# A change to a kernel

A Trainium2 kernel in Tile for eight cores. Each change is traced through the code before it is run; then its result is given, and at the end why.

## The inputs

From the reference program:

~~~python
kernel_name = 'mk_flamingo_gated_d1_seqx_r8_fe298c'
~~~

The reference program's inputs, by name, type and shape, before any split over the cores:

~~~text
x: bfloat16 [32, 56, 256]
ctx_2048: bfloat16 [32, 1500, 256]
g_xattn: bfloat16 [1]
g_ffn: bfloat16 [1]
L0_xattn_Wq: bfloat16 [256, 256]
L0_xattn_Wk: bfloat16 [256, 256]
L0_xattn_Wv: bfloat16 [256, 256]
L0_ffn_W_gate: bfloat16 [16, 256]
L0_ffn_W_qkv: bfloat16 [768, 256]
~~~

## The kernel

This version passes the check below.

~~~python
import concourse.bass as bass
import concourse.tile as tile
from concourse import mybir
BF = mybir.dt.bfloat16
F32 = mybir.dt.float32
U32 = mybir.dt.uint32
ACTF = mybir.ActivationFunctionType
ALU = mybir.AluOpType
AX = mybir.AxisListType
ENG = mybir.EngineType
NB = 4
NT = 56
D = 256
CT = 125
NCH = 12
NC = NB * NCH
GROUPS = [(4 * i, 4) for i in range(12)]
NG = len(GROUPS)
LOC = {}
for _g, (_a, _n) in enumerate(GROUPS):
    for _k in range(_n):
        LOC[_a + _k] = (_g, _k)
SC8 = 8 ** -0.5
SUM_LO, SUM_HI = 2.0 ** -60, 2.0 ** 60
GS = 18
def input_shard_spec():
    ax = ("core_a", "core_b", "hbm")
    return {"x": (ax, None, None), "ctx_2048": (ax, None, None)}
def kernel(tc, ins, outs):
    with tc.manual_schedule(engines={ENG.PE, ENG.Activation, ENG.DVE, ENG.Pool}):
        body(tc, ins, outs)
def body(tc, ins, outs):
    nc = tc.nc
    x, ctx = ins["x"], ins["ctx_2048"]
    out = outs[0]
    Wq, Wk, Wv = ins["L0_xattn_Wq"], ins["L0_xattn_Wk"], ins["L0_xattn_Wv"]
    Wg, Wqkv = ins["L0_ffn_W_gate"], ins["L0_ffn_W_qkv"]
    with (
        tc.sbuf_pool(name="const", bufs=1) as cp,
        tc.sbuf_pool(name="work", bufs=2) as wp,
        tc.psum_pool(name="ps_s", bufs=3) as psS,
        tc.psum_pool(name="ps_x", bufs=1) as psX,
        tc.psum_pool(name="ps_y", bufs=1) as psY,
    ):
        nc.scalar.preload_act_table_set("natural_log_exp_and_others")
        ident = cp.tile([128, 128], BF, name="ident")
        nc.gpsimd.memset(ident[:], 1.0)
        nc.gpsimd.affine_select(out=ident[:], in_=ident[:], pattern=[[-1, 128]], compare_op=ALU.is_equal,
                                fill=0.0, base=0, channel_multiplier=1)
        ctT = [cp.tile([128, 2, 512], BF, name=f"ctT{G}") for G in range(NG)]
        xx = cp.tile([128, 2, D], BF, name="xx")
        xt = [xx[:, p] for p in range(2)]
        w_r = cp.tile([128, 2, 2, D], BF, name="w_r")
        wq_n = cp.tile([128, 2, D], BF, name="wq_n")
        wkvT = cp.tile([128, 2, 4, 128], BF, name="wkvT")
        wqT = cp.tile([128, 2, 2, 128], BF, name="wqT")
        w2T = cp.tile([128, 2, 6, 128], BF, name="w2T")
        wgT = cp.tile([128, 2, 16], BF, name="wgT")
        gx = cp.tile([128, 2], BF, name="gx")
        nc.vector.memset(xx[:], 0.0)
        warm = cp.tile([128, 512], BF, name="warm")
        nc.vector.memset(warm[:], 0.0)
        x_v = x[:].rearrange("(p b) n d -> b n p d", b=2)
        ctx_f = ctx[:].rearrange("b n d -> (b n) d")
        c_s = [500 * G // 16 * 16 for G in range(NG)]
        def load_ctx(G):
            nc.sync.dma_start_transpose(out=ctT[G][:], in_=ctx_f[c_s[G]:c_s[G] + 512])
        nc.scalar.dma_start(out=xx[0:NT], in_=x_v[0])
        nc.scalar.dma_start(out=xx[64:64 + NT], in_=x_v[1])
        nc.scalar.dma_start(out=wq_n[:], in_=Wq[:].rearrange("(h i) c -> i h c", i=128))
        load_ctx(0)
        nc.sync.dma_start_transpose(out=w_r[:, 0], in_=Wk[:])
        nc.sync.dma_start_transpose(out=w_r[:, 1], in_=Wv[:])
        nc.gpsimd.dma_start(out=gx[:, 0:1], in_=ins["g_xattn"][:].unsqueeze(0).to_broadcast([128, 1]))
        nc.gpsimd.dma_start(out=gx[:, 1:2], in_=ins["g_ffn"][:].unsqueeze(0).to_broadcast([128, 1]))
        for G in range(1, NG):
            load_ctx(G)
        nc.sync.dma_start_transpose(out=w2T[:].rearrange("p c k n -> p c (k n)"), in_=Wqkv[:])
        nc.sync.dma_start_transpose(out=wgT[:], in_=Wg[:])
        eps6 = cp.tile([128, 1], F32, name="eps6")
        nc.vector.memset(eps6[:], 1e-6)
        eps5 = cp.tile([128, 1], F32, name="eps5")
        nc.vector.memset(eps5[:], 1e-5)
        bm4 = cp.tile([128, 2, 2], BF, name="bm4")
        bm16 = cp.tile([128, 8], BF, name="bm16")
        with nc.allow_low_precision(reason="exact 0/1 masks"):
            nc.vector.tensor_reduce(bm4[:], ident[:].rearrange("p (j g d i) -> p g i j d", j=4, g=2, i=2), AX.XY, ALU.add)
            nc.vector.tensor_reduce(bm16[:], ident[:].rearrange("p (a d) -> p a d", a=8), AX.X, ALU.add)
        kT = [cp.tile([128, 2, n, 128], BF, name=f"kT{g}") for g, (_, n) in enumerate(GROUPS)]
        kv = [cp.tile([CT, n, 32, GS], BF, name=f"kv{g}") for g, (_, n) in enumerate(GROUPS)]
        for g in range(NG):
            nc.vector.memset(kv[g][:, :, 16:32, 16:17], 1.0)
        NP = 5
        P = [cp.tile([128, 32, 64], BF, name=f"P{i}") for i in range(NP)]
        for t in P:
            nc.gpsimd.memset(t[:, :, NT:64], 0.0)
        for g in range(NG):
            nc.gpsimd.memset(kT[g][:, :, :, CT:128], 0.0)
        bm4f = cp.tile([128, 4, NT], BF, name="bm4f")
        nc.gpsimd.tensor_copy(bm4f[:], bm4[:].rearrange("p g i -> p (g i)").unsqueeze(2).to_broadcast([128, 4, NT]))
        bm16f = cp.tile([128, 8, NT], BF, name="bm16f")
        nc.gpsimd.tensor_copy(bm16f[:], bm16[:].unsqueeze(2).to_broadcast([128, 8, NT]))
        qbd = [cp.tile([128, 2, 4, NT], BF, name=f"qbd{b}") for b in range(NB)]
        att = [cp.tile([128, 32, 8], F32, name=f"att{p}") for p in range(2)]
        for p in range(2):
            nc.gpsimd.memset(att[p][:], 0.0)
        acc = [cp.tile([128, 16, 17], F32, name=f"acc{b}") for b in range(NB)]
        def S_(shape, dt, nm):
            return psS.tile(shape, dt, name=nm, tag="s")
        def X(shape, dt, nm):
            return psX.tile(shape, dt, name=nm, tag="x")
        def Y(shape, dt, nm):
            return psY.tile(shape, dt, name=nm, tag="y")
        def warm_up(ps, n):
            for _ in range(n):
                nc.tensor.matmul(ps[:], ident[:], warm[:], start=True, stop=True, skip_group_check=True)
        wps = Y([128, 512], F32, "warm")
        warm_up(wps, 6)
        def rsqrt_(dst, src, scale, epst, n, tag):
            t = wp.tile([128, n], F32, name="rs" + tag)
            p = src.shape[0]
            nc.scalar.activation(t[0:p], src, ACTF.Ln, bias=epst[0:p], scale=scale)
            nc.scalar.activation(dst, t[0:p], ACTF.Exp, scale=-0.5)
        def qpath(p, alloc, evac):
            st = wp.tile([128, 6], F32, name="stq")
            mv = wp.tile([128, 2], F32, name="mvq")
            nc.vector.bn_stats(st[:], xt[p])
            nc.vector.bn_aggr(mv[:], st[:])
            yield
            rstd = wp.tile([128, 1], F32, name="rstdq")
            rsqrt_(rstd[:], mv[:, 1:2], 1.0, eps5, 1, "lnq")
            if p == 1:
                yield
            h = wp.tile([128, D], BF, name="hq")
            nc.vector.tensor_scalar(h[:], xt[p], mv[:, 0:1], rstd[:], ALU.subtract, ALU.mult)
            yield
            ps = alloc([128, 2, 128], BF, "hT")
            for c in range(2):
                nc.tensor.transpose(ps[:, c, :], h[:, 128 * c:128 * c + 128], ident[:])
            hT = wp.tile([128, 2, 128], BF, name="hTq")
            evac(hT[:], ps[:])
            yield
            ps = alloc([128, 2, 8, 8, 2], F32, "qps")
            for c in range(2):
                nc.tensor.matmul(ps[:], hT[:, c, :], wqT[:, :, c], start=(c == 0), stop=(c == 1))
            q = wp.tile([128, 16, 8, 2], F32, name="q_f", bufs=1)
            sq = wp.tile([128, 16, 8, 2], F32, name="q_sq", bufs=1)
            pq = ps[:].rearrange("p h g d i -> p (h g) d i")
            if p == 0:
                nc.scalar.activation(sq[:], pq, ACTF.Square)
                nc.vector.tensor_copy(q[:], pq)
            else:
                nc.vector.tensor_copy(q[:], pq)
                nc.gpsimd.tensor_tensor(sq[:], q[:], q[:], ALU.mult)
                yield
            ss = wp.tile([128, 16, 2], F32, name="q_ss")
            nc.vector.tensor_reduce(ss[:], sq[:].rearrange("p g d i -> p g i d"), AX.X, ALU.add)
            yield
            r = wp.tile([128, 16, 2], F32, name="q_r")
            rsqrt_(r[:].rearrange("p g i -> p (g i)"), ss[:].rearrange("p g i -> p (g i)"), 0.125, eps6, 32, "q")
            yield
            qh = wp.tile([128, 16, 8, 2], BF, name="q_h")
            (nc.vector if p == 0 else nc.gpsimd).tensor_tensor(
                qh[:], q[:], r[:].unsqueeze(2).to_broadcast([128, 16, 8, 2]), ALU.mult)
            yield
            pt = alloc([128, 2, 128], BF, "qT")
            qf = qh[:].rearrange("p g d i -> p (g d i)")
            for c in range(2):
                nc.tensor.transpose(pt[:, c, :], qf[:, 128 * c:128 * c + 128], ident[:])
            qT = wp.tile([128, 2, 128], BF, name="qT_sb")
            evac(qT[:], pt[:])
            for b2 in range(2):
                b = 2 * p + b2
                for c in range(2):
                    nc.vector.tensor_tensor(
                        qbd[b][:, c], qT[:, c, 64 * b2:64 * b2 + NT].unsqueeze(1).to_broadcast([128, 4, NT]),
                        bm4f[:], ALU.mult)
                if b == 0:
                    yield
            yield
        rss, kns = {}, {}
        def ctk(u, c):
            G, k = LOC[u]
            o = 500 * G - c_s[G] + CT * k
            return ctT[G][:, c, o:o + CT]
        def kv_out(u):
            G, k = LOC[u]
            if G not in rss:
                rss[G] = wp.tile([CT, GROUPS[G][1], 16, 2], F32, name="kss", bufs=3)
            return G, k
        def st_KV(u, alloc=None, mode="pool"):
            G, k = kv_out(u)
            ps = (alloc or X)([128, 32, 16], F32, "kvp")
            for c in range(2):
                nc.tensor.matmul(ps[0:CT], ctk(u, c), wkvT[:, c], start=(c == 0), stop=(c == 1))
            kk = kv[G][:, k, 0:16, 0:16]
            sq = wp.tile([CT, 16, 8, 2], F32, name="ksq", bufs=2)
            if mode == "act":
                nc.scalar.activation(sq[:].rearrange("p g d i -> p g (d i)"), ps[0:CT, 0:16], ACTF.Square)
                nc.vector.tensor_copy(kk, ps[0:CT, 0:16])
                nc.vector.tensor_reduce(rss[G][:, k], sq[:].rearrange("p g d i -> p g i d"), AX.X, ALU.add)
                return lambda: nc.scalar.copy(kv[G][:, k, 16:32, 0:16], ps[0:CT, 16:32])
            if mode.startswith("evac"):
                nc.scalar.copy(kv[G][:, k, :, 0:16], ps[0:CT])
            else:
                nc.vector.tensor_copy(kv[G][:, k, :, 0:16], ps[0:CT])
            nc.gpsimd.tensor_tensor(sq[:].rearrange("p g d i -> p g (d i)"), kk, kk, ALU.mult)
            if mode.endswith("last"):
                return lambda: nc.vector.tensor_reduce(rss[G][:, k], sq[:].rearrange("p g d i -> p g i d"),
                                                       AX.X, ALU.add)
            t1 = wp.tile([CT, 16, 4, 2], F32, name="kt1", bufs=2)
            nc.gpsimd.tensor_tensor(t1[:], sq[:, :, 0:4], sq[:, :, 4:8], ALU.add)
            t2 = wp.tile([CT, 16, 2, 2], F32, name="kt2", bufs=2)
            nc.gpsimd.tensor_tensor(t2[:], t1[:, :, 0:2], t1[:, :, 2:4], ALU.add)
            nc.gpsimd.tensor_tensor(rss[G][:, k], t2[:, :, 0], t2[:, :, 1], ALU.add)
        def st_KV2(u, mode):
            G, k = kv_out(u)
            ps = S_([128, 2, 512], F32, "kvp2")
            for e in range(2):
                for c in range(2):
                    nc.tensor.matmul(ps[0:CT, e], ctk(u + e, c), wkvT[:, c], start=(c == 0), stop=(c == 1))
            sq = wp.tile([CT, 2, 16, 8, 2], F32, name="ksq2", bufs=2)
            pv = ps[0:CT].rearrange("p e (g d) -> p e g d", d=16)
            dst = kv[G][:, k:k + 2, :, 0:16]
            if mode == "act":
                nc.scalar.activation(sq[:].rearrange("p e g d i -> p e (g d i)"), ps[0:CT, :, 0:256], ACTF.Square)
            def evac():
                if u == 2:
                    nc.vector.tensor_copy(kv[G][:, k:k + 2, 0:16, 0:16], pv[:, :, 0:16])
                    nc.scalar.copy(kv[G][:, k:k + 2, 16:32, 0:16], pv[:, :, 16:32])
                else:
                    nc.scalar.copy(dst, pv)
                if mode == "pool":
                    kk = kv[G][:, k:k + 2, 0:16, 0:16]
                    nc.gpsimd.tensor_tensor(sq[:].rearrange("p e g d i -> p e g (d i)"), kk, kk, ALU.mult)
            def red():
                nc.vector.tensor_reduce(
                    rss[G][:, k:k + 2].rearrange("p e g i -> p (e g) i"), sq[:].rearrange("p e g d i -> p (e g) i d"),
                    AX.X, ALU.add)
            return evac, red
        rts = {}
        lns = {}
        def st_LN(G):
            n = GROUPS[G][1]
            lns[G] = wp.tile([CT, n * 32], F32, name="rsk")
            nc.scalar.activation(lns[G][:], rss[G][:].rearrange("p k g i -> p (k g i)"), ACTF.Ln, bias=eps6[0:CT],
                                 scale=0.125)
        def st_EX(G):
            rts[G] = wp.tile([CT, GROUPS[G][1], 16, 2], BF, name="kr_r", bufs=3)
            nc.scalar.activation(rts[G][:].rearrange("p k g i -> p (k g i)"), lns[G][:], ACTF.Exp, scale=-0.5)
        def st_LE(G):
            st_LN(G)
            st_EX(G)
        def st_mul(G):
            n = GROUPS[G][1]
            kn = wp.tile([CT, n, 16, 8, 2], BF, name="kn", bufs=2)
            kns[G] = kn
            for k in range(n):
                nc.vector.tensor_tensor(
                    kn[:, k], kv[G][:, k, 0:16, 0:16].rearrange("p g (d i) -> p g d i", i=2),
                    rts[G][:, k].unsqueeze(2).to_broadcast([CT, 16, 8, 2]), ALU.mult)
        def st_kT(G, alloc=None, evac=None):
            c0, n = GROUPS[G]
            ps = (alloc or Y)([128, 2, n, 128], BF, "kTp")
            for k in range(n):
                kf = kns[G][:, k].rearrange("p g d i -> p (g d i)")
                for h in range(2):
                    nc.tensor.transpose(ps[:, h, k, 0:CT], kf[:, 128 * h:128 * h + 128], ident[0:CT, 0:CT])
            (evac or nc.vector.tensor_copy)(kT[G][:, :, :, 0:CT], ps[:, :, :, 0:CT])
        pairs = {}
        def st_S(c):
            b = c // NCH
            pr = [psS.tile([128, 2, 512], F32, name="s", tag="s") for _ in range(2)]
            pairs[c] = pr
            for h in range(2):
                for j in range(4):
                    sl = slice(32 * j, 32 * j + 32)
                    nc.tensor.matmul(pr[j // 2][:, j % 2, 224 * h:224 * h + 224], kT[LOC[c][0]][sl, h, LOC[c][1]],
                                     qbd[b][sl, h].rearrange("p a n -> p (a n)"), start=(h == 0), stop=True,
                                     skip_group_check=True)
        def st_E(c, t):
            Pt = P[c % NP]
            nc.scalar.activation(
                Pt[:, 16 * t:16 * t + 16, 0:NT].rearrange("p (j s) n -> p j s n", j=2),
                pairs[c][t][:, :, 0:448].rearrange("p j (s n) -> p j s n", n=NT), ACTF.Exp, scale=SC8)
        def st_PV(c, n=2, alloc=None):
            b = c // NCH
            ps = (alloc or Y)([128, 16, 17], F32, "pv")
            first = True
            for cc in range(c, c + n):
                Pt = P[cc % NP]
                for j in range(4):
                    for h in range(2):
                        for g2 in range(2):
                            sidx = (j * 2 + h) * 2 + g2
                            gp = 8 * h + 2 * j + g2
                            nc.tensor.matmul(ps[:, gp], Pt[0:CT, 2 * sidx:2 * sidx + 2].rearrange("p a n -> p (a n)"),
                                             kv[LOC[cc][0]][:, LOC[cc][1], 16 + gp, 0:17], start=first,
                                             stop=(cc == c + n - 1),
                                             skip_group_check=True)
                            first = False
            if c % NCH == 0:
                nc.vector.tensor_copy(acc[b][:], ps[:])
            else:
                nc.vector.tensor_tensor(acc[b][:], ps[:], acc[b][:], ALU.add)
        def finish(b):
            p, b2 = b // 2, b % 2
            rec = wp.tile([128, 16], F32, name="rec")
            nc.vector.reciprocal(rec[:], acc[b][:, :, 16])
            av = att[p][:].rearrange("p (g two) d -> p g two d", two=2)
            for o in range(2):
                nc.vector.tensor_tensor(
                    av[64 * b2:64 * b2 + NT, :, o, :], acc[b][64 * o:64 * o + NT, :, 8 * o:8 * o + 8],
                    rec[64 * o:64 * o + NT].unsqueeze(2).to_broadcast([NT, 16, 8]), ALU.mult)
        tg = cp.tile([128, 2], F32, name="tg")
        cmask = cp.tile([128, 8, NT], BF, name="cmask")
        iota16 = cp.tile([128, 16], F32, name="iota16")
        ebuf = cp.tile([128, 16, 64], BF, name="ebuf")
        vbd = [cp.tile([128, 2, 17], BF, name=f"vbd{b2}") for b2 in range(2)]
        def gates():
            gs = cp.tile([128, 2], F32, name="gs")
            nc.gpsimd.tensor_scalar(gs[:], gx[:], 0.0, 2.0, ALU.is_ge, ALU.mult)
            nc.gpsimd.tensor_scalar(gs[:], gs[:], -1.0, None, ALU.add)
            ga = cp.tile([128, 2], F32, name="ga")
            nc.gpsimd.tensor_tensor(ga[:], gx[:], gs[:], ALU.mult)
            yield
            ge = cp.tile([128, 2], F32, name="ge")
            nc.scalar.activation(ge[:], ga[:], ACTF.Exp, scale=-2.0)
            gl = cp.tile([128, 2], F32, name="gl")
            nc.scalar.activation(gl[:], ge[:], ACTF.Ln, bias=1.0)
            gd = cp.tile([128, 2], F32, name="gd")
            nc.scalar.activation(gd[:], gl[:], ACTF.Exp, scale=-1.0)
            yield
            gn = cp.tile([128, 2], F32, name="gn")
            nc.gpsimd.tensor_scalar(gn[:], ge[:], -1.0, 1.0, ALU.mult, ALU.add)
            nc.gpsimd.tensor_tensor(gn[:], gn[:], gs[:], ALU.mult)
            nc.gpsimd.tensor_tensor(tg[:], gn[:], gd[:], ALU.mult)
            yield
        def ffn_memsets():
            nc.gpsimd.memset(cmask[:], 0.0)
            for b2 in range(2):
                sl = slice(64 * b2, 64 * b2 + 64)
                nc.gpsimd.affine_select(out=cmask[sl], in_=cmask[sl], pattern=[[0, 8], [-1, NT]],
                                        compare_op=ALU.is_ge, fill=-1e30, base=0, channel_multiplier=1)
            nc.gpsimd.iota(iota16[:], pattern=[[1, 16]], base=0, channel_multiplier=0,
                           allow_small_or_imprecise_dtypes=True)
            nc.gpsimd.memset(ebuf[:], 0.0)
            nc.gpsimd.memset(rmask[:], 0.0)
            for b2 in range(2):
                nc.gpsimd.memset(rmask[64 * b2:64 * b2 + NT], 1.0)
                nc.gpsimd.memset(vbd[b2][:], 0.0)
                for o in range(2):
                    nc.gpsimd.memset(vbd[b2][64 * o:64 * o + 64, o, 16:17], 1.0)
        def ffn(p, res):
            x1 = wp.tile([128, D], F32, name="x1")
            nc.vector.scalar_tensor_tensor(x1[:], att[p][:].rearrange("p h d -> p (h d)"), tg[:, 0:1], xt[p],
                                           ALU.mult, ALU.add)
            st = wp.tile([128, 6], F32, name="stf")
            mv = wp.tile([128, 2], F32, name="mvf")
            nc.vector.bn_stats(st[:], x1[:])
            nc.vector.bn_aggr(mv[:], st[:])
            yield
            rstd = wp.tile([128, 1], F32, name="rstdf")
            rsqrt_(rstd[:], mv[:, 1:2], 1.0, eps5, 1, "lnf")
            yield
            hb = wp.tile([128, D], BF, name="hf")
            nc.vector.tensor_scalar(hb[:], x1[:], mv[:, 0:1], rstd[:], ALU.subtract, ALU.mult)
            yield
            ps = X([128, 2, 128], BF, "hT")
            for c in range(2):
                nc.tensor.transpose(ps[:, c, :], hb[:, 128 * c:128 * c + 128], ident[:])
            hT = wp.tile([128, 2, 128], BF, name="hTf")
            nc.vector.tensor_copy(hT[:], ps[:])
            yield
            tail = p == 1
            AX_, AY_ = (S_, S_) if tail else (X, Y)
            if tail:
                pg = X([128, 16], F32, "pgate")
                pq = Y([128, 2, 128], F32, "pqT")
            pkv = AX_([128, 2, 16, 16], F32, "pkv")
            if tail:
                pas = [S_([128, 448], F32, "pa") for _ in range(2)]
            def mm_gate():
                for c in range(2):
                    nc.tensor.matmul(pg[:], hT[:, c], wgT[:, c], start=(c == 0), stop=(c == 1), skip_group_check=True)
            def mm_q():
                for h in range(2):
                    for c in range(2):
                        nc.tensor.matmul(pq[:, h], w2T[:, c, h], hT[:, c], start=(c == 0), stop=(c == 1),
                                         skip_group_check=True)
            def mm_kv(k0, k1):
                for c in range(2):
                    nc.tensor.matmul(pkv[:, k0:k1], hT[:, c], w2T[:, c, 2 + 2 * k0:2 + 2 * k1], start=(c == 0 and k0 == 0),
                                     stop=(c == 1), skip_group_check=True)
            def mm_mask(h):
                nc.tensor.matmul(pas[h][:], ident[:], cmask[:], start=True, stop=False, skip_group_check=True)
            if tail:
                mm_gate()
                mm_kv(0, 1)
                mm_q()
                mm_kv(1, 2)
                mm_mask(0)
                mm_mask(1)
            else:
                mm_kv(0, 2)
                yield
                pgq = Y([128, 272], F32, "pgq")
                pg, pq = pgq[:, 256:272], pgq[:, 0:256].rearrange("p (h n) -> p h n", h=2)
                mm_gate()
                mm_q()
            lg = wp.tile([128, 16], F32, name="lg")
            nc.vector.tensor_copy(lg[:], pg[:])
            mx = wp.tile([128, 8], F32, name="mx")
            nc.vector.max(mx[:], lg[:])
            mi = wp.tile([128, 8], U32, name="mi")
            nc.vector.max_index(mi[:], mx[:], lg[:])
            nmx = wp.tile([128, 1], F32, name="nmx")
            nc.vector.tensor_scalar(nmx[:], mx[:, 0:1], -1.0, None, ALU.mult)
            mif = wp.tile([128, 1], F32, name="mif")
            nc.vector.tensor_copy(mif[:], mi[:, 0:1])
            qTf = wp.tile([128, 2, 128], BF, name="qTf")
            if p == 0:
                nc.vector.tensor_copy(qTf[:], pq[:])
            else:
                nc.scalar.copy(qTf[:], pq[:])
            oh = wp.tile([128, 16], F32, name="oh")
            nc.vector.tensor_scalar(oh[:], iota16[:], mif[:], None, ALU.is_equal)
            tmp = wp.tile([128, 2, 16, 16], F32, name="ktmp", bufs=1)
            sel = wp.tile([128, 2, 16], F32, name="sel")
            def select(kq):
                nc.vector.tensor_tensor(tmp[:, kq], pkv[:, kq].rearrange("p h d -> p d h"),
                                        oh[:].unsqueeze(1).to_broadcast([128, 16, 16]), ALU.mult)
                nc.vector.tensor_reduce(sel[:, kq], tmp[:, kq], AX.X, ALU.add)
            select(0)
            krep = wp.tile([128, 8, 16], BF, name="krep")
            nc.vector.tensor_copy(krep[:], sel[:, 0:1, :].to_broadcast([128, 8, 16]))
            yield
            eg = wp.tile([128, 16], F32, name="eg")
            se = wp.tile([128, 1], F32, name="se")
            nc.scalar.activation(eg[:], lg[:], ACTF.Exp, bias=nmx[:], accum_out=se[:])
            yield
            pkT = Y([128, 128], BF, "pkT")
            nc.tensor.transpose(pkT[:], krep[:].rearrange("p a d -> p (a d)"), ident[:])
            kTs = wp.tile([128, 128], BF, name="kTs")
            nc.vector.tensor_copy(kTs[:], pkT[:])
            kbd = wp.tile([128, 2, 8, NT], BF, name="kbd", bufs=1)
            for b2 in range(2):
                nc.vector.tensor_tensor(
                    kbd[:, b2], kTs[:, 64 * b2:64 * b2 + NT].unsqueeze(1).to_broadcast([128, 8, NT]),
                    bm16f[:], ALU.mult)
            select(1)
            top1 = wp.tile([128, 1], F32, name="top1")
            nc.vector.reciprocal(top1[:], se[:])
            yield
            if not tail:
                pas = [alloc([128, 448], F32, "pa") for alloc in (X, Y)]
                mm_mask(0)
                mm_mask(1)
            for h in range(2):
                for b2 in range(2):
                    sl = slice(64 * b2, 64 * b2 + 64)
                    nc.tensor.matmul(pas[h][sl], qTf[:, h, sl], kbd[:, b2], start=False, stop=True,
                                     skip_group_check=True)
            for b2 in range(2):
                sl = slice(64 * b2, 64 * b2 + 64)
                for o in range(2):
                    nc.gpsimd.tensor_scalar(vbd[b2][64 * o:64 * o + 64, o, 0:16], sel[sl, 1], top1[sl], None, ALU.mult)
            am = wp.tile([128, 2, 8], F32, name="am")
            asb = wp.tile([128, 2, 8, NT], F32, name="asb", bufs=1)
            def soft(h):
                nc.scalar.activation(ebuf[:, 8 * h:8 * h + 8, 0:NT], asb[:, h], ACTF.Exp, scale=0.25)
            for h in range(2):
                pav = pas[h][:].rearrange("p (h k) -> p h k", k=NT)
                nc.vector.tensor_reduce(am[:, h], pav, AX.X, ALU.max)
                nc.vector.tensor_tensor(asb[:, h], pav, am[:, h].unsqueeze(2).to_broadcast([128, 8, NT]), ALU.subtract)
                if p == 1:
                    soft(h)
            yield
            if p == 0:
                soft(0)
                soft(1)
            yield
            ev = ebuf[:].rearrange("p (j two) k -> p j (two k)", two=2)
            eT = wp.tile([128, 8, 128], BF, name="eT", bufs=1)
            for h in range(2):
                if h == 0 or tail:
                    pe = (X, Y)[h]([128, 8, 128], BF, "pe")
                for j in range(4 * h, 4 * h + 4):
                    nc.tensor.transpose(pe[:, j], ev[:, j], ident[:])
                nc.vector.tensor_copy(eT[:, 4 * h:4 * h + 4], pe[:, 4 * h:4 * h + 4])
            yield
            py = (S_ if tail else Y)([128, 8, 34], F32, "py")
            for j in range(8):
                for b2 in range(2):
                    sl = slice(64 * b2, 64 * b2 + 64)
                    nc.tensor.matmul(py[sl, j], eT[:, j, sl], vbd[b2][:].rearrange("p o e -> p (o e)"),
                                     start=True, stop=True)
            pyv = py[:].rearrange("p j (o e) -> p (j o) e", o=2)
            ry = wp.tile([128, 16], F32, name="ry")
            nc.vector.reciprocal(ry[:], pyv[:, :, 16])
            yn = wp.tile([128, 16, 16], F32, name="yn")
            nc.vector.tensor_tensor(yn[:], pyv[:, :, 0:16], ry[:].unsqueeze(2).to_broadcast([128, 16, 16]), ALU.mult)
            xo = xos[:, p]
            nc.vector.scalar_tensor_tensor(xo, yn[:].rearrange("p h d -> p (h d)"), tg[:, 1:2], x1[:],
                                           ALU.mult, ALU.add)
            res[p] = xo
            yield
        oks = cp.tile([128, NB, 2, 16], BF, name="oks")
        rmask = cp.tile([128, 1], BF, name="rmask")
        cnt = cp.tile([1, 1], mybir.dt.int32, name="cnt")
        def check_rows(b):
            s = acc[b][:, :, 16]
            nc.gpsimd.tensor_scalar(oks[:, b, 0], s, SUM_LO, None, ALU.is_ge)
            nc.gpsimd.tensor_scalar(oks[:, b, 1], s, SUM_HI, None, ALU.is_le)
        def guard():
            ps = X([1, NB * 32], F32, "cnt")
            nc.tensor.matmul(ps[:], rmask[:], oks[:].rearrange("p b t g -> p (b t g)"), start=True, stop=True)
            nc.vector.tensor_reduce(cnt[:], ps[:], AX.X, ALU.min)
        def safe_attention():
            for b in range(NB):
                for gp in range(16):
                    h, j, g2 = gp // 8, (gp % 8) // 2, gp % 2
                    sl = slice(32 * j, 32 * j + 32)
                    lhs = qbd[b][sl, h, 2 * g2:2 * g2 + 2].rearrange("p a n -> p (a n)")
                    t = [S_([128, 2, 512], F32, "fs") for _ in range(2)]
                    for G in range(3):
                        nc.tensor.matmul(t[G // 2][0:2 * NT, G % 2], lhs,
                                         kT[3 * b + G][sl, h].rearrange("p k m -> p (k m)"), start=True, stop=True)
                    v = [t[i][0:2 * NT].rearrange("p e (k m) -> p e k m", m=128)[:, 0:2 - i, :, 0:CT] for i in range(2)]
                    mx = wp.tile([128, 3], F32, name="fmx")
                    nc.vector.tensor_reduce(mx[0:2 * NT, 0:1], v[0], AX.XYZ, ALU.max)
                    nc.vector.tensor_reduce(mx[0:2 * NT, 1:2], v[1], AX.XYZ, ALU.max)
                    nc.vector.tensor_tensor(mx[0:2 * NT, 2:3], mx[0:2 * NT, 0:1], mx[0:2 * NT, 1:2], ALU.max)
                    nm = wp.tile([128, 1], F32, name="fnm")
                    nc.vector.tensor_scalar(nm[0:2 * NT], mx[0:2 * NT, 2:3], -SC8, None, ALU.mult)
                    pf = wp.tile([128, 3, 4, CT], BF, name="fp", tag="asb", bufs=1)
                    for i in range(2):
                        nc.scalar.activation(pf[0:2 * NT, 2 * i:2 * i + 2 - i], v[i], ACTF.Exp, bias=nm[0:2 * NT],
                                             scale=SC8)
                    pt = P[gp % NP]
                    for i in range(2):
                        tr = (X, Y)[i]([128, 6, 2 * NT], BF, "ft")
                        for k in range(6):
                            kk = 6 * i + k
                            nc.tensor.transpose(tr[0:CT, k], pf[0:2 * NT, kk // 4, kk % 4], ident[0:2 * NT, 0:2 * NT])
                        nc.vector.tensor_copy(pt[0:CT, 12 * i:12 * i + 12, 0:NT],
                                              tr[0:CT].rearrange("p k (o n) -> p (k o) n", n=NT))
                    po = S_([128, 17], F32, "fo")
                    for kk in range(NCH):
                        nc.tensor.matmul(po[:], pt[0:CT, 2 * kk:2 * kk + 2].rearrange("p a n -> p (a n)"),
                                         kv[3 * b + kk // 4][:, kk % 4, 16 + gp, 0:17], start=(kk == 0),
                                         stop=(kk == NCH - 1))
                    nc.vector.tensor_copy(acc[b][:, gp], po[:])
                finish(b)
        xos = cp.tile([128, 2, D], BF, name="xos")
        every = cp.tile([128, 8, 2, D], BF, name="every")
        out_v = out[:].rearrange("(r q b) n f -> q b n r f", q=2, b=2)
        def send():
            with tc.collective(replica_groups=[list(range(8))], shared_outs=[every[:]], sems=1) as cc:
                (recv,) = cc.sems
                cc.remote_dma_broadcast_einops(every[:], xos[:], remote_sem=recv, repeat="R p q f -> S p R q f")
                cc.wait_inc(recv, 16, acquire=[every[:]])
            for b2 in range(2):
                for p in range(2):
                    (nc.sync, nc.scalar)[p].dma_start(out=out_v[p, b2], in_=every[64 * b2:64 * b2 + NT, :, p])
        vcopy, acopy = nc.vector.tensor_copy, nc.scalar.copy
        q0 = qpath(0, S_, acopy)
        q1 = qpath(1, Y, vcopy)
        ga = gates()
        ffn_memsets()
        next(q0)
        next(q0)
        ps = X([128, 2, 2, 128], BF, "wt")
        for h in range(2):
            for c in range(2):
                nc.tensor.transpose(ps[:, h, c], wq_n[:, h, 128 * c:128 * c + 128], ident[:])
        acopy(wqT[:].rearrange("p h c (g d i) -> p (h c g) d i", d=8, i=2),
              ps[:].rearrange("p h c (g i d) -> p (h c g) d i", i=2, d=8))
        next(q0)
        for c in range(2):
            for m in range(2):
                wv = w_r[:, m, c].rearrange("p (n two) -> p two n", two=2)
                vcopy(wkvT[:, c, m].rearrange("p (g d i) -> p g d i", d=8, i=2),
                      wv[:, 0].rearrange("p (g i d) -> p g d i", i=2, d=8))
                acopy(wkvT[:, c, 2 + m], wv[:, 1])
        next(q0)
        e0, r0 = st_KV2(0, "act")
        e0()
        r0()
        next(q0)
        next(q0)
        e2, r2 = st_KV2(2, "act")
        r2()
        e4, r4 = st_KV2(4, "pool")
        e4()
        e6, r6 = st_KV2(6, "pool")
        next(q0)
        st_LE(0)
        e2()
        st_mul(0)
        e6()
        st_kT(0, Y, vcopy)
        res = {}
        f0, f1 = ffn(0, res), ffn(1, res)
        pre, mid, post, act = {}, {}, {}, {}
        def at(d, t, f, *a):
            d.setdefault(t, []).append((f, a))
        for G in range(1, NG):
            A, n = GROUPS[G]
            if G > 1:
                for k in range(n):
                    at(mid, A - 8 + k, st_KV, A + k)
            at(post, max(A - 4, 1), st_LE, G)
            at(post, max(A - 3, 1), st_mul, G)
            at(pre, A - 2, st_kT, G)
        at(post, 6, lambda: next(q0))
        at(act, 3, lambda: next(ga))
        at(act, 4, lambda: next(ga))
        for d, t in ((post, 5), (act, 7), (post, 7), (pre, 8), (pre, 12), (post, 14), (act, 16), (post, 16), (pre, 20)):
            at(d, t, lambda: next(q1, None))
        at(act, 12, lambda: next(ga))
        for d, t in ((post, 26), (act, 28), (post, 28), (post, 30), (post, 41), (post, 42), (act, 44), (post, 44),
                     (post, 45), (act, 47), (post, 47)):
            at(d, t, lambda: next(f0))
        due = [r4, r6]
        for c in range(NC):
            st_S(c)
            for r in due:
                r()
            st_E(c, 0)
            for f, a in post.get(c, []):
                if f is st_LE and c > 1:
                    st_LN(*a)
            for f, a in act.get(c, []):
                f(*a)
            st_E(c, 1)
            for f, a in post.get(c, []):
                if f is st_LE:
                    if c <= 1:
                        st_LN(*a)
                    st_EX(*a)
            reds = []
            for f, a in mid.get(c, []):
                u = a[0]
                r = f(u, None, "last" if u % 4 == 3 or (u % 2 and u < 16) else "pool")
                if r:
                    reds.append(r)
            if c % 2 and c > 1:
                st_PV(c - 3, 2 if c < NC - 1 else 3)
                if c % NCH == 1:
                    finish((c - 13) // NCH)
                    check_rows((c - 13) // NCH)
            for f, a in pre.get(c, []):
                f(*a)
            due = reds
            for f, a in post.get(c, []):
                if f is not st_LE:
                    f(*a)
        st_PV(NC - 1, 1, S_)
        finish(NB - 1)
        check_rows(NB - 1)
        for _ in range(3):
            next(f1)
        for _ in f0:
            pass
        for _ in range(5):
            next(f1)
        guard()
        flag = nc.values_load(cnt[0:1, 0:1], min_val=0, max_val=2 * NT)
        for _ in f1:
            pass
        with tc.If(flag < 2 * NT, preferred_fallthrough_block=False):
            safe_attention()
            for p in range(2):
                for _ in ffn(p, res):
                    pass
        send()
~~~

## The check

Each version is built for the chip and then run in the instruction-level simulator with its race detector on. The run must end, and the outputs must be finite and agree with the reference within bounds. A version can fail by a data race, a semaphore race, a deadlock, NaN or inf, wrong values, a read of memory that it has not written, or a refusal by the build. The simulator fills memory that was never written with NaN and refuses most reads of bytes that still belong to an earlier tile. Tile gives a tile its slot at its first write; tiles of one tag take their slots in the order in which the code first writes them, while other ready work may be reordered; a deadlock over slots is found when the kernel is built.

## Change 1, to the kernel above

~~~diff
--- before.py
+++ after.py
@@ -115,7 +115,7 @@
             for _ in range(n):
                 nc.tensor.matmul(ps[:], ident[:], warm[:], start=True, stop=True, skip_group_check=True)
         wps = Y([128, 512], F32, "warm")
-        warm_up(wps, 6)
+        warm_up(wps, 8)
         def rsqrt_(dst, src, scale, epst, n, tag):
             t = wp.tile([128, n], F32, name="rs" + tag)
             p = src.shape[0]
@@ -213,31 +213,29 @@
             t2 = wp.tile([CT, 16, 2, 2], F32, name="kt2", bufs=2)
             nc.gpsimd.tensor_tensor(t2[:], t1[:, :, 0:2], t1[:, :, 2:4], ALU.add)
             nc.gpsimd.tensor_tensor(rss[G][:, k], t2[:, :, 0], t2[:, :, 1], ALU.add)
-        def st_KV2(u, mode):
+        def st_KV2(u):
             G, k = kv_out(u)
             ps = S_([128, 2, 512], F32, "kvp2")
             for e in range(2):
                 for c in range(2):
                     nc.tensor.matmul(ps[0:CT, e], ctk(u + e, c), wkvT[:, c], start=(c == 0), stop=(c == 1))
             sq = wp.tile([CT, 2, 16, 8, 2], F32, name="ksq2", bufs=2)
+            sqf = sq[:].rearrange("p e g d i -> p e g (d i)")
             pv = ps[0:CT].rearrange("p e (g d) -> p e g d", d=16)
             dst = kv[G][:, k:k + 2, :, 0:16]
-            if mode == "act":
-                nc.scalar.activation(sq[:].rearrange("p e g d i -> p e (g d i)"), ps[0:CT, :, 0:256], ACTF.Square)
-            def evac():
-                if u == 2:
-                    nc.vector.tensor_copy(kv[G][:, k:k + 2, 0:16, 0:16], pv[:, :, 0:16])
-                    nc.scalar.copy(kv[G][:, k:k + 2, 16:32, 0:16], pv[:, :, 16:32])
-                else:
-                    nc.scalar.copy(dst, pv)
-                if mode == "pool":
-                    kk = kv[G][:, k:k + 2, 0:16, 0:16]
-                    nc.gpsimd.tensor_tensor(sq[:].rearrange("p e g d i -> p e g (d i)"), kk, kk, ALU.mult)
+            def square():
+                nc.scalar.activation(sqf, pv[:, :, 0:16], ACTF.Square)
+            def square_pool():
+                nc.gpsimd.tensor_tensor(sqf, dst[:, :, 0:16], dst[:, :, 0:16], ALU.mult)
             def red():
                 nc.vector.tensor_reduce(
                     rss[G][:, k:k + 2].rearrange("p e g i -> p (e g) i"), sq[:].rearrange("p e g d i -> p (e g) i d"),
                     AX.X, ALU.add)
-            return evac, red
+            def keys(eng):
+                eng(dst[:, :, 0:16], pv[:, :, 0:16])
+            def vals(eng):
+                eng(dst[:, :, 16:32], pv[:, :, 16:32])
+            return square, square_pool, red, keys, vals
         rts = {}
         lns = {}
         def st_LN(G):
@@ -577,29 +575,35 @@
         acopy(wqT[:].rearrange("p h c (g d i) -> p (h c g) d i", d=8, i=2),
               ps[:].rearrange("p h c (g i d) -> p (h c g) d i", i=2, d=8))
         next(q0)
+        warm_up(wps, 1)
         for c in range(2):
             for m in range(2):
                 wv = w_r[:, m, c].rearrange("p (n two) -> p two n", two=2)
                 vcopy(wkvT[:, c, m].rearrange("p (g d i) -> p g d i", d=8, i=2),
                       wv[:, 0].rearrange("p (g i d) -> p g d i", i=2, d=8))
-                acopy(wkvT[:, c, 2 + m], wv[:, 1])
+                (vcopy, acopy)[c](wkvT[:, c, 2 + m], wv[:, 1])
         next(q0)
-        e0, r0 = st_KV2(0, "act")
-        e0()
+        sq0, _, r0, k0, v0 = st_KV2(0)
+        sq0()
         r0()
         next(q0)
         next(q0)
-        e2, r2 = st_KV2(2, "act")
+        sq2, _, r2, k2, v2 = st_KV2(2)
+        sq2()
+        k0(acopy)
         r2()
-        e4, r4 = st_KV2(4, "pool")
-        e4()
-        e6, r6 = st_KV2(6, "pool")
+        k2(vcopy)
+        _, sq4, r4, k4, v4 = st_KV2(4)
+        st_LE(0)
         next(q0)
-        st_LE(0)
-        e2()
+        v0(acopy)
         st_mul(0)
-        e6()
+        v2(acopy)
+        k4(acopy)
+        v4(acopy)
+        sq4()
         st_kT(0, Y, vcopy)
+        r6 = st_KV(6, X, "last")
         res = {}
         f0, f1 = ffn(0, res), ffn(1, res)
         pre, mid, post, act = {}, {}, {}, {}
@@ -609,10 +613,11 @@
             A, n = GROUPS[G]
             if G > 1:
                 for k in range(n):
-                    at(mid, A - 8 + k, st_KV, A + k)
-            at(post, max(A - 4, 1), st_LE, G)
-            at(post, max(A - 3, 1), st_mul, G)
+                    at(mid, A - 7 + k, st_KV, A + k)
+            at(post, A - 3, st_LE, G)
+            at(post, A - 3, st_mul, G)
             at(pre, A - 2, st_kT, G)
+        at(mid, 0, st_KV, 7)
         at(post, 6, lambda: next(q0))
         at(act, 3, lambda: next(ga))
         at(act, 4, lambda: next(ga))
~~~

### Trace

1. Hunks in order.
   - `warm_up(wps, 8)`: two more matmuls into the `"y"` tile.
   - `st_KV2(u)`: loses `mode` and returns five closures: ACT square, Pool square, reduce, key copy and value copy. It touches one tag-`"s"` PSUM tile, `ksq2`, `kv[G]` and `rss[G]`.
   - `warm_up(wps, 1)` comes after the third `next(q0)`.
   - `(vcopy, acopy)[c]` moves one half of the value weight copies to VectorE.
   - The prologue is reordered: units 0, 2 and 4 use `st_KV2`, and unit 6 uses `st_KV(6, X, "last")`.
   - The loop schedule changes: `mid` at `A - 7 + k`, `post` at `A - 3`, and unit 7 at `mid` 0.

2. Is the late `warm_up(wps, 1)` safe on tag `"y"`, which has one slot? `wps` is the first Y tile. `q0` allocates through `S_`, the `wt` tile uses X, and `q1` has not started. The next Y tile is `kTp` in `st_kT(0, Y, vcopy)`, written after the last warm matmul. Nothing reads `wps`, and its matmuls read `ident` and `warm`, both already written. The slot passes on in order, so this closes.

3. Are the new closures legal in shape? `dst` is `[125, 2, 32, 16]`, so `dst[:, :, 0:16]` is `[125, 2, 16, 16]`. `pv` is the PSUM view `[125, 2, 32, 16]`, and its slice matches. `sqf` is `[125, 2, 16, 16]`. The Pool square reads `dst`, which is SBUF, so the Trainium skill's PSUM rule that GpSimd has no PSUM access is kept. VectorE and ScalarE read PSUM and write SBUF. `(vcopy, acopy)[c]` copies SBUF to SBUF in bf16. All legal.

4. Who writes each `kv` part before it is read? For group 0, `k0(acopy)` and `k2(vcopy)` write the keys that `st_mul(0)` reads, and both come earlier in the code. `v0` and `v2` write the values that `st_PV` reads at c=3. For unit 4, `k4` precedes `sq4`, which reads the keys, and `r4` runs inside c=0 through `due`. For `rss[0]`, `r0` fills 0:2 and `r2` fills 2:4 before `st_LE(0)`. The data coverage is complete.

5. PSUM space: an `"s"` tile of `[128, 2, 512]` F32 is 4 KiB, or two banks. Three slots make six banks, and X and Y take one each, so all eight are in use. No fourth `"s"` slot exists.

6. `q0` is counted by yields with p=0.
   - First `next`: statistics. Second: `h`, the `p == 1` yield being skipped.
   - Third: `hT` in an S tile, evacuated. Fourth: `qps` in an S tile, both reads, then `ss`.
   - Fifth: `r`. Sixth: `qh`.
   - Seventh: `pt = alloc([128, 2, 128], BF, "qT")`, an S tile, two transposes, then `evac(qT[:], pt[:])` with `evac = acopy`, then `qbd[0]`.

   The calls are two at the start, one after `wt`, one after the weight copies and two after `r0()`. The one after `st_LE(0)` is therefore the seventh.

7. S tiles in first-write order in the new prologue: `hT`, `qps`, kvp2(0), kvp2(2), kvp2(4), then `pt`. `hT` takes slot 0 and is freed by its `acopy`. `qps` takes slot 1 and is freed by `Square` and `tensor_copy`. kvp2(0) takes slot 2. kvp2(2) and kvp2(4) take the two freed slots. When `pt` asks, who has left a slot?
   - kvp2(0): `sq0()` and `k0(acopy)` have been written. `v0(acopy)` has not; it stands after `next(q0)`.
   - kvp2(2): `sq2()` and `k2(vcopy)` have been written. `v2(acopy)` stands after `st_mul(0)`.
   - kvp2(4): nothing has read it yet; `k4` and `v4` come later.

   All three slots are held.

8. Does the earlier version have the same hold? There `e0()` had emptied kvp2(0) and `e4()` had emptied kvp2(4) before `pt`. The held tiles were kvp2(2), until `e2()`, and kvp2(6), until `e6()`. One slot was free, so `pt` could be written. The change removes exactly that free slot by splitting `e0` into `k0` and `v0`, and by leaving `k4` and `v4` until later.

9. Can the hold resolve? The first possible release is kvp2(0) through `v0(acopy)`, a ScalarE instruction. Code order on ScalarE is: `st_LE(0)`, then `evac(qT[:], pt[:])`, then `v0`. The `pt` transposes on TensorE wait for `v0`. The `qT` copy waits for those transposes. `v0` stands behind the `qT` copy on the same engine. The chain is `pt` transposes → `v0` → `qT` copy → `pt` transposes, a closed cycle.

10. Could ScalarE take `v0` first? `v0` needs only the kvp2(0) matmuls, so a free scheduler could lift it above the `qT` copy. But the body runs under `tc.manual_schedule(engines={ENG.PE, ENG.Activation, ENG.DVE, ENG.Pool})`, which names Activation and PE. By its name, and by the hand-placed closures throughout, it keeps those engines in code order. The Trainium skill states that the ScalarE queue is strict FIFO, so nothing is lifted at run time either. The implementation of `manual_schedule` is not printed; this is the one residual doubt. The other releasers, `v2`, `k4` and `v4`, are also ScalarE instructions after the same `qT` copy, so no other slot helps.

11. The remaining places, briefly. `r6 = st_KV(6, X, "last")` uses X after `wt` has been evacuated, and returns the reduction used in `due`. Unit 7 runs at c=0; u % 4 == 3 gives `"last"`, and its reduction runs in c=1 as `due`. `st_LE(1)` at post 1 follows it, because c <= 1 places `st_LN` after `st_E(c, 1)`. `st_mul(1)` ends c=1 and `st_kT(1)` is in `pre` of c=2, ahead of `st_S(4)`.

12. Middle trip, G=2, A=8: units 8 to 11 at c=1 to 4, with unit 11's reduction due at c=5 before `st_LN` at c=5. `st_mul` is at 5 and `st_kT` at 6, ahead of `st_S(8)`. Last, G=11, A=44: units at 37 to 40, reduction at 41, `st_LE` and `st_mul` at 41, `st_kT` at 42. Each producer precedes its reader. `rss` has three buffers, and at most two groups overlap. These changes hold.

13. Weighing: shapes, coverage and the shifted loop schedule hold. The fault is the slot cycle of steps 7 to 9. It does not depend on timing, since every releaser of an `"s"` slot sits behind the copy that waits for one. It would be met when the kernel is built, as a slot deadlock. The forecast is a deadlock, with the remaining doubt resting on whether Activation is really held to code order.

Verdict before the run: it deadlocks (chance of passing: 10 in 100).

### Result

The version deadlocked.

~~~text
concourse.bass_interp.DeadlockException: Deadlock detected!
Tile qT_354 (needed by I-355, InstMatmult from kernel.py::169) is waiting for a slot of tag 's' of pool 'ps_s' (bufs=3); all of that tag's slots are held by kvp2_319, kvp2_333, kvp2_344.
If the tiles on a line above must be live at the same time, raise bufs= for their tag or give some of them another tag.
Core 0, ins I-356, InstMatmult from kernel.py::169 deadlocked waiting for instruction I-355, InstMatmult from kernel.py::169 to start in instruction I-356
Core 0, ins I-358, InstTensorCopy from kernel.py::171 deadlocked waiting for instruction I-355, InstMatmult from kernel.py::169 to complete in instruction I-358
Core 0, ins I-358, InstTensorCopy from kernel.py::171 deadlocked waiting for instruction I-356, InstMatmult from kernel.py::169 to complete in instruction I-358
Core 0, ins I-359, InstTensorTensor from kernel.py::175 deadlocked waiting for instruction I-358, InstTensorCopy from kernel.py::171 to complete in instruction I-359
Core 0, ins I-360, InstTensorTensor from kernel.py::175 deadlocked waiting for instruction I-358, InstTensorCopy from kernel.py::171 to complete in instruction I-360
Core 0, ins I-360, InstTensorTensor from kernel.py::175 deadlocked waiting for instruction I-359, InstTensorTensor from kernel.py::175 to start in instruction I-360
Core 0, ins I-361, InstTensorCopy from kernel.py::237 deadlocked waiting for instruction I-358, InstTensorCopy from kernel.py::171 to start in instruction I-361
Core 0, ins I-363, InstTensorTensor from kernel.py::257 deadlocked waiting for instruction I-360, InstTensorTensor from kernel.py::175 to start in instruction I-363
Core 0, ins I-364, InstTensorTensor from kernel.py::257 deadlocked waiting for instruction I-363, InstTensorTensor from kernel.py::257 to start in instruction I-364
Core 0, ins I-365, InstTensorTensor from kernel.py::257 deadlocked waiting for instru
~~~

## Trying a fix

Steps 7 to 9 found this: kvp2_319, kvp2_333 and kvp2_344 are units 0, 2 and 4. I-355 belongs to qT_354; I-361, line 237, is `v0(acopy)`, waiting for I-358, the `evac` at line 171. Moving `v0(acopy)` before `next(q0)` empties unit 0's tile.

~~~diff
--- before.py
+++ after.py
@@ -596,6 +596,6 @@
         _, sq4, r4, k4, v4 = st_KV2(4)
         st_LE(0)
+        v0(acopy)
         next(q0)
-        v0(acopy)
         st_mul(0)
         v2(acopy)
~~~

With `v0` ahead of the `qT` copy, kvp2(0) has all its readers before `pt` asks for a slot, so one of three is free. `v2` and `v4` empty the other two before `st_S(0)` asks for its pair. No instruction or PSUM bank is added. The X tile is free of key work from c=41, when `pkv` takes it. The remaining risk is a fault in the shifted loop that the deadlock hid. Chance of passing: 90 in 100.

The patched version passed the check.

The run confirms the forecast: the slot cycle is gone, and the shifted loop hid no second fault for the check. The patched version was not run on a chip. The patch cures the fault by moving one line. It gives up only the place of `v0(acopy)` after the `qT` copy, so that copy now follows it on ScalarE. Evacuating `qT` on VectorE would also take it out of the queue in front of `v0`.

## Why change 1 failed

A tile gets its slot at its first write. When every slot of the tag is held, that write waits until one of the holders has had its last access. If every holder has a reader queued behind the new tile's own evacuation on a manually scheduled engine, no order of events frees a slot. That a tile gets its slot at its first write comes from the section on the check, the engine order from the message.

On a chip. The build stops while the instructions are being ordered, so no program exists and nothing reaches a chip.

The trace in hindsight. The forecast was right, and steps 7 to 9 decided it. The counts recheck: six `next(q0)` calls precede the seventh, and the passing kernel had one slot free. Step 4 is false in part: "`v0` and `v2` write the values that `st_PV` reads at c=3". At c=3 the call is `st_PV(0, 2)`, units 0 and 1, so only `v0`'s values are read; `v2`'s units 2 and 3 are first read at c=5. Step 11 gives a wrong reason: `st_LE(1)` follows unit 7's reduction because `due` runs before `st_E(c, 0)`, wherever `st_LN` stands around `st_E(c, 1)`. Neither point touches the finding. Step 10's doubt about `manual_schedule` is settled by the message, where the value copy waits for the `qT` copy to start. The patched version's pass bears out what steps 11 and 12 say of the loop, as far as the check goes.

To carry over. When a change splits a PSUM tile's read-out into several closures or delays one, list at each later first write of that tag which tiles still have an access to come, and, if they hold every slot, check that at least one of them is released by accesses that do not wait for the new tile, either directly or by being queued behind its evacuation, or behind any other instruction that waits for it, on the same engine.
